# A change to a kernel

A Trainium2 kernel in raw Bass. Each change is traced through the code before it is run; then its result is given, and at the end why.

## The inputs

From the reference program:

~~~python
kernel_name = 'mk_decoder_preln_d1_seqx_r2_9a0aab'
~~~

The reference program's inputs, by name, type and shape:

~~~text
x: float32 [8, 512, 512]
ctx_1024: float32 [8, 77, 512]
L0_attn_basis_w: float32 [64, 512]
L0_attn_core: float32 [64, 64]
L0_attn_head_residual: float32 [16, 64, 64]
L0_attn_v_w: float32 [512, 512]
L0_attn_v_b: float32 [512]
L0_attn_o_w: float32 [512, 512]
L0_attn_o_b: float32 [512]
L0_xattn_Wq: float32 [512, 512]
L0_xattn_bq: float32 [512]
L0_xattn_Wk: float32 [512, 512]
L0_xattn_bk: float32 [512]
L0_xattn_Wv: float32 [512, 512]
L0_xattn_bv: float32 [512]
L0_xattn_Wo: float32 [512, 512]
L0_xattn_bo: float32 [512]
L0_ffn_router_w: float32 [8, 512]
L0_ffn_router_bias: float32 [8]
L0_ffn_sw1: float32 [512, 1024]
L0_ffn_sw3: float32 [512, 1024]
L0_ffn_sw2: float32 [1024, 512]
L0_ffn_ew1: float32 [8, 512, 512]
L0_ffn_ew2: float32 [8, 512, 512]
~~~

## The kernel

This version passes the check below. Parts that the changes do not touch are left out, as marked.

~~~python
from contextlib import ExitStack
import concourse.bass as bass
from concourse import mybir
ALU = mybir.AluOpType
ACT = mybir.ActivationFunctionType
F32 = mybir.dt.float32
F16 = mybir.dt.float16
AX_X = mybir.AxisListType.X
P = 128
B, T, C = 8, 512, 512
TT = T // P
KT = C // P
H, R, HD = 16, 64, 32
S = 77
# ... lines 15 to 17 left out
WSCALE = 32.0
# ... lines 19 to 24 left out
def wait(eng, s, value):
    if not isinstance(value, int) or value > 0:
        eng.wait_ge(s, value)
# ... lines 28 to 31 left out
def rest_jobs():
    jobs = [(2, ("yT", 0)), (2, ("yT", 1)), (3, ("yT", 2)), (3, ("yT", 3)),
            (5, ("o", 0)), (6, ("o", 1)), (7, ("o", 2)), (8, ("o", 3)),
            (9, ("ctxT", 0)), (10, ("k", 0)), (11, ("cv", 0)),
# ... lines 36 to 38 left out
    for t in range(TT):
        s = 24 + 6 * t
        places = [(0, ("cpT", 4 * t)), (0, ("cpT", 4 * t + 1)), (2, ("cpT", 4 * t + 2)), (2, ("cy", 2 * t)),
                  (3, ("cpT", 4 * t + 3)), (5, ("cy", 2 * t + 1))]
# ... lines 43 to 50 left out
AHEAD_JOBS = [(17, ("x1T", 0)), (18, ("x1T", 1)), (19, ("x1T", 2)), (20, ("x1T", 3)), (23, ("latent", 0)),
              (28, ("v", 0)), (34, ("v", 1)), (40, ("v", 2)), (46, ("v", 3)), (61, ("left", 0))]
START_JOBS = [("x1T", c) for c in range(KT)] + [("latent", 0), ("v", 0), ("left", 0), ("v", 1), ("v", 2), ("v", 3)]
K_LOW_STEP, XN2_STEP, XN3_STEP = 14, 12, 58
LN1_STEPS, XN1_STEP = (8, 9, 10, 11), 15
def build_attention(nc, sem, x, ctx_in, weights, rwT, logits, x2_dram, xn_dram, xT_dram):
    basisT, core, coreT, head_res, wvT, bv, woT, bo, xwqT, xbq, xwkT, xbk, xwvT, xbv, xwoT, xbo = weights
    with ExitStack() as keep:
        def sb(name, shape, dt):
            return keep.enter_context(nc.sbuf_tensor(name, shape, dt))
        w_names = ["wv", "wo", "xwq", "xwk", "xwv", "xwo"]
        W = {n: sb(n, [P, 2, KT, C], F16) for n in w_names}
        w_basis = sb("w_basis", [P, 2, KT, P], F16)
        head_mat = sb("head_mat", [P, H, P], F16)
# ... lines 65 to 73 stand in the diff
        neg_half = sb("neg_half", [P, TT], F32)
        router = sb("router", [P, 2, KT, NE], F16)
        with ExitStack() as prep:
            def tmp(name, shape, dt):
                return prep.enter_context(nc.sbuf_tensor(name, shape, dt))
            raw = {n: tmp("raw_" + n, [P, KT, C], F32) for n in w_names}
            raw_basis = tmp("raw_basis", [P, KT, R], F32)
            raw_router = tmp("raw_router", [P, KT, NE], F32)
            raw_heads = tmp("raw_heads", [P, H, R], F32)
# ... lines 83 to 88 stand in the diff
            w_high, w_low = sem("w_high"), sem("w_low")
            pool_made, head_step, head_high = sem("pool_made"), sem("head_step"), sem("head_high")
            bias_scaled = sem("bias_scaled")
            with nc.Block() as block:
                @block.sync
                def _(sp):
                    for half in (0, R):
                        sp.dma_start(raw_heads[half:half + R], head_res.rearrange("h r s -> r h s")).then_inc(small_loaded, 16)
                        sp.dma_start(raw_core[half:half + R, 0, :], core).then_inc(small_loaded, 16)
                        sp.dma_start(raw_core[half:half + R, 1, :], coreT).then_inc(small_loaded, 16)
                    sp.dma_start(raw_basis[:], basisT.rearrange("(a p) n -> p a n", p=P)).then_inc(small_loaded, 16)
# ... lines 100 to 107 stand in the diff
                def _(pool):
                    nc.gpsimd.memset(neg_half[:], -0.5).then_inc(pool_made, 1)
# ... lines 110 to 116 stand in the diff
                    nc.gpsimd.affine_select(out=causal[:], in_=causal[:], compare_op=ALU.is_ge, fill=-BIG, base=0,
                                            pattern=[[-1, P]], channel_multiplier=1).then_inc(pool_made, 1)
# ... lines 119 to 124 stand in the diff
                    for half in range(2):
                        nc.scalar.activation(w_basis[:, 0, :, half * R:half * R + R], raw_basis[:], ACT.Copy,
                                             scale=WSCALE).then_inc(w_high, 1)
                    nc.scalar.activation(router[:, 0], raw_router[:], ACT.Copy, scale=WSCALE).then_inc(w_high, 1)
                    act.wait_ge(head_step, 6)
                    nc.scalar.activation(head_mat[:, :, 0:R], raw_heads[:], ACT.Copy, scale=MSCALE).then_inc(head_high, 1)
                    for n in w_names:
                        act.wait_ge(w_loaded[n], 16)
                        nc.scalar.activation(W[n][:, 0], raw[n][:], ACT.Copy, scale=WSCALE).then_inc(w_high, 1)
                @block.vector
                def _(dve):
                    dve.wait_ge(small_loaded, 16 * 8)
                    nc.vector.tensor_reduce(head_sum[:], raw_heads[:].rearrange("p h s -> p s h"), AX_X,
                                            ALU.add).then_inc(head_step, 1)
                    nc.vector.tensor_tensor(core_sum[:], raw_core[:, 0], raw_core[:, 1], ALU.add).then_inc(head_step, 1)
                    dve.wait_ge(head_step, 2)
                    nc.vector.tensor_scalar(core_sum[:], core_sum[:], 0.5 / H, None, ALU.mult).then_inc(head_step, 1)
                    nc.vector.tensor_scalar(head_sum[:], head_sum[:], 1.0 / H, None, ALU.mult).then_inc(head_step, 1)
                    dve.wait_ge(head_step, 4)
                    nc.vector.tensor_tensor(shared[:], core_sum[:], head_sum[:], ALU.subtract).then_inc(head_step, 1)
                    dve.wait_ge(head_step, 5)
                    nc.vector.tensor_tensor(raw_heads[:], raw_heads[:],
                                            shared[:].unsqueeze(1).broadcast_to([P, H, R]), ALU.add).then_inc(head_step, 1)
                    for half in range(2):
                        dve.wait_ge(w_high, half + 1)
                        cols = slice(half * R, half * R + R)
                        nc.vector.scalar_tensor_tensor(w_basis[:, 1, :, cols], raw_basis[:], WSCALE,
                                                       w_basis[:, 0, :, cols], ALU.mult, ALU.subtract).then_inc(w_low, 1)
                    dve.wait_ge(w_high, 3)
                    nc.vector.scalar_tensor_tensor(router[:, 1], raw_router[:], WSCALE, router[:, 0],
                                                   ALU.mult, ALU.subtract).then_inc(w_low, 1)
                    dve.wait_ge(head_step, 6)
                    dve.wait_ge(head_high, 1)
                    nc.vector.scalar_tensor_tensor(head_mat[R:P, :, 0:R], raw_heads[R:P], MSCALE,
                                                   head_mat[R:P, :, 0:R], ALU.mult, ALU.subtract).then_inc(head_step, 1)
                    dve.wait_ge(head_step, 7)
                    nc.vector.tensor_copy(head_mat[:, :, R:P], head_mat[:, :, 0:R]).then_inc(head_step, 1)
                    for k, n in enumerate(w_names):
                        dve.wait_ge(w_high, 4 + k)
                        nc.vector.scalar_tensor_tensor(W[n][:, 1], raw[n][:], WSCALE, W[n][:, 0],
                                                       ALU.mult, ALU.subtract).then_inc(w_low, 1)
        x_in = sb("x_in", [P, TT, C], F32)
        x_res = sb("x_res", [P, TT, C], F32)
        xn = sb("xn", [P, TT, C], F32)
# ... lines 169 to 173 left out
        x1T = sb("x1T", [P, 2, KT, T], F16)
        xT = sb("xT", [P, 2, KT, T], F16)
        latents = sb("latents", [P, 2, 2, T], F16)
        values_of = sb("values_of", [P, 2, 2, TT, H, VW], F16)
        left = sb("left", [P, 2, T], F16)
        neg_max = sb("neg_max", [P, STEPS], F32)
        probs = sb("probs", [P, TT, T], F32)
        probsT = sb("probsT", [P, 4, 2, T], F16)
        sums = sb("sums", [P, 2, TT], F32)
        y = sb("y", [P, TT, C], F32)
        yT = sb("yT", [P, 2, KT, T], F16)
        qT = sb("qT", [P, 2, NG, T], F16)
        ctxT = sb("ctxT", [P, 2, KT, S], F16)
        k_sum = sb("k_sum", [P, NG, S], F32)
        k_diag = sb("k_diag", [P, 2, NG, HG * S], F16)
        c_values = sb("c_values", [S, 2, H, VW], F16)
        c_max = sb("c_max", [P, 2, H], F32)
        c_probs = sb("c_probs", [P, 2, H, S], F32)
        c_probsT = sb("c_probsT", [S, NG, 2, HG * P], F16)
        c_sums = sb("c_sums", [P, 2, H], F32)
        score_bank = [keep.enter_context(nc.psum_tensor(f"score_bank{i}", [P, 512], F32)) for i in range(2)]
        probsT_bank = [keep.enter_context(nc.psum_tensor(f"probsT_bank{i}", [P, 512], F32)) for i in range(2)]
# ... lines 196 to 198 left out
        x2_stored, xn_stored, xT_stored = sem("x2_stored"), sem("xn_stored"), sem("xT_stored")
        ln_stats, ln_moments, ln_pool, ln_scale, ln_done = (
            [sem(f"{name}{n + 1}") for n in range(3)] for name in ("ln_stats", "ln_moments", "ln_pool", "ln_scale", "ln_done"))
        stores_passed = sem("stores_passed")
        ones_set = sem("ones_set")
# ... lines 204 to 214 stand in the diff
        def of_batch(v, b, names):
            return v[b] if isinstance(b, int) else v[bass.ds(b, 1)].rearrange(f"o {names} -> (o {names.split()[0]}) " + " ".join(names.split()[1:]))
        def low(out, in_, scale, high):
            return nc.vector.scalar_tensor_tensor(out, in_, scale, high, ALU.mult, ALU.subtract)
        def jobs_of(heads, rest, ahead):
            steps = {k: [] for k in range(H * TT)}
# ... lines 221 to 226 left out
            if heads:
                for h in range(1, H):
# ... lines 229 to 232 left out
        class Turn:
            def __init__(self, b, parity, heads, rest, ahead, jobs_before, high_before):
# ... lines 235 to 241 left out
                self.g = b * (H * TT)
            def number(self, job):
                return self.order.index(job)
            def done(self, job):
                return self.jobs + self.number(job) + 1
# ... lines 247 to 253 left out
        def turns(eng, body):
# ... lines 255 to 259 left out
            with eng.Fori(0, (B - 2) // 2) as i:
                for k in range(2):
                    done = i * 2 + k
# ... lines 263 to 269 left out
        class Start:
# ... lines 271 to 274 left out
            number, done, high, bank, bank_free = Turn.number, Turn.done, Turn.high, Turn.bank, Turn.bank_free
        start = Start()
        with nc.Block() as block:
            @block.sync
            def _(sp):
# ... lines 280 to 283 left out
                def body(t):
                    b = t.b
                    if t.ahead:
                        prev = start.done(("x1T", KT - 1)) if isinstance(b, int) else None
                        sp.wait_ge(job_ready, prev if prev is not None else t.jobs)
                        load_x(b + 1)
                    if t.rest:
# ... lines 291 to 294 left out
                        sp.wait_ge(job_done, t.done(("xo", TT - 1)))
                        sp.dma_start(of_batch(x2_v, b - 1, "p a c"), x_res[:]).then_inc(x2_stored, 16)
                        sp.wait_ge(ln_done[2], b * TT)
                        sp.dma_start(of_batch(xn_v, b - 1, "p a c"), xn[:]).then_inc(xn_stored, 16)
                        sp.wait_ge(job_done, t.done(("x3T", KT - 1)))
# ... lines 300 to 305 left out
            def _(pool):
# ... lines 307 to 310 left out
                for parity in range(2):
                    nc.gpsimd.memset(values_of[:, parity, 0, :, :, HD:VW], WSCALE).then_inc(ones_set, 1)
                nc.gpsimd.memset(c_values[:, 0, :, HD:VW], WSCALE).then_inc(ones_set, 1)
                def scale_of(n, i):
                    wait_apart(pool, ln_moments[n], i * TT + TT, pool_waits)
                    nc.gpsimd.tensor_scalar(rstd[:, n], moments[:, n, :, 1], 1.0, EPS, ALU.mult, ALU.add).then_inc(ln_pool[n], 1)
                    pool.wait_ge(ln_pool[n], i * 3 + 1)
                    nc.gpsimd.tensor_tensor(rstd[:, n], rstd[:, n], neg_half[:], ALU.pow).then_inc(ln_pool[n], 1)
                    pool.wait_ge(ln_pool[n], i * 3 + 2)
# ... lines 320 to 335 stand in the diff
                        scale_of(1, b - 1)
                    if t.ahead:
                        scale_of(0, b + 1)
                    if t.rest:
# ... lines 340 to 347 stand in the diff
            def _(act):
                def copy_high(out, in_, scale=1.0):
                    return nc.scalar.activation(out, in_, ACT.Copy, scale=scale)
                def job(t, name, i):
                    if name in UNSPLIT:
# ... lines 353 to 357 left out
                    act.wait_ge(job_ready, t.done((name, i)))
                    src = t.bank((name, i))
                    if name == "latent":
                        ins = copy_high(t.next_latent[:, 0], src[:], 0.25 / WSCALE)
                    elif name == "v":
                        ins = copy_high(t.next_values[:, 0, i, :, 0:HD], src[:].rearrange("p (h d) -> p h d", h=H))
                    elif name == "left":
                        ins = copy_high(left[:, i % 2], src[:], 0.5 / 16)
                    elif name == "x1T":
                        ins = copy_high(x1T[:, 0, i], src[:])
# ... lines 368 to 375 left out
                    elif name == "ctxT":
                        ins = copy_high(ctxT[:, 0], src[:, 0:KT * S].rearrange("p (c s) -> p c s", c=KT))
                    elif name == "cv":
                        ins = copy_high(c_values[:, 0, :, 0:HD], src[0:S].rearrange("p (h d) -> p h d", h=H))
# ... lines 380 to 384 left out
                def after_job(t, name, i):
                    if name == "k":
                        act.wait_ge(job_done, t.done((name, i)))
                        for j in range(HG):
                            rows = slice(j * HD, j * HD + HD)
                            copy_high(k_diag[rows, 0, :, j * S:j * S + S], k_sum[rows]).then_inc(k_high, 1)
                    if name == "cs" and i % NG == NG - 1:
                        act.wait_ge(job_done, t.done((name, i)))
                        tile = i // NG
                        nc.scalar.activation(c_probs[:, tile % 2], c_probs[:, tile % 2], ACT.Exp, scale=XSCALE).then_inc(c_exp_done, 1)
                def probs_high(t, j):
                    n = (j % TT + 1) * P
                    act.wait_ge(pT_ready, t.g + j + 1)
                    if j >= 4:
                        act.wait_ge(y_ready, t.g + j - 3)
# ... lines 400 to 420 left out
            def _(dve):
                def moments_of(n, i, tile, src):
                    nc.vector.bn_stats(stats[:, n, tile], src[:, tile]).then_inc(ln_stats[n], 1)
                    for done in ([tile - 1] if tile > 0 else []) + ([tile] if tile == TT - 1 else []):
                        wait_apart(dve, ln_stats[n], i * TT + done + 1, dve_waits)
                        nc.vector.bn_aggr(moments[:, n, done], stats[:, n, done]).then_inc(ln_moments[n], 1)
                def normalise(n, i, out, src):
                    dve.wait_ge(ln_scale[n], i + 1)
                    for tile in range(TT):
                        nc.vector.tensor_scalar(out[:, tile], src[:, tile], rstd[:, n, tile:tile + 1], shift[:, n, tile:tile + 1],
                                                ALU.mult, ALU.add).then_inc(ln_done[n], 1)
# ... lines 432 to 435 left out
                def first_half(t, name, i):
                    if name == "cs":
                        dve.wait_ge(job_ready, t.done((name, i)))
                        scores, top = cross_scores(t.bank((name, i)), i)
                        nc.vector.tensor_reduce(top, scores, AX_X, ALU.max).then_inc(c_max_done, 1)
                    if name == "cy":
                        dve.wait_ge(job_ready, t.done((name, i)))
                        heads, total = cross_heads(t.bank((name, i)), i)
                        nc.vector.reciprocal(total, heads[:, :, HD]).then_inc(c_sums_done, 1)
                def job(t, name, i):
# ... lines 446 to 448 left out
                    elif name in UNSPLIT:
                        dve.wait_ge(job_ready, t.done((name, i)))
# ... lines 451 to 477 left out
                    elif name == "cs":
                        tile, m = i // NG, i % NG
                        scores, top = cross_scores(src, i)
                        dve.wait_ge(c_max_done, (t.b - 1) * (TT * NG) + i + 1)
# ... lines 482 to 485 left out
                    elif name == "cy":
                        tile, half = i // 2, i % 2
                        heads, total = cross_heads(src, i)
                        dve.wait_ge(c_sums_done, (t.b - 1) * (2 * TT) + i + 1)
# ... lines 490 to 495 left out
                    elif name == "logits":
                        at = (t.b - 1) * TT
                        dst = logits[:, at:at + TT] if isinstance(t.b, int) else logits[:, bass.ds(at, TT)]
                        ins = nc.vector.tensor_scalar(dst, src[:, 0:TT * NE].rearrange("p (t e) -> p t e", t=TT), 1.0 / WSCALE, None,
                                                      ALU.mult)
                    ins.then_inc(job_done, 1)
                    if name == "k":
                        wait_apart(dve, job_done, t.done((name, i)), dve_waits)
                def between(t, k):
                    for name, i in t.steps.get(k - 1, []):
                        if name in ("o", "xo"):
                            wait_apart(dve, job_done, t.done((name, i)), dve_waits)
                            moments_of(1 if name == "o" else 2, t.b - 1, i, x_res)
                    if t.rest and k == K_LOW_STEP:
                        for j in range(HG):
                            dve.wait_ge(k_high, (t.b - 1) * HG + j + 1)
                            rows = slice(j * HD, j * HD + HD)
                            nc.vector.tensor_tensor(k_diag[rows, 1, :, j * S:j * S + S], k_sum[rows],
                                                    k_diag[rows, 0, :, j * S:j * S + S], ALU.subtract).then_inc(k_low, 1)
                    if t.rest and k == XN2_STEP:
                        dve.wait_ge(stores_passed, t.b)
                        normalise(1, t.b - 1, xn, x_res)
                    if t.rest and k == XN3_STEP:
                        normalise(2, t.b - 1, xn, x_res)
# ... lines 520 to 527 left out
                    nc.vector.tensor_reduce(neg_max[:, k % STEPS:k % STEPS + 1], score_bank[k % 2][:, 0:n], AX_X, ALU.max,
                                            negate=True).then_inc(max_done, 1)
                def probs_low(t, j):
                    n = (j % TT + 1) * P
                    dve.wait_ge(pT_high, t.g + j + 1)
                    nc.vector.tensor_tensor(probsT[:, j % 4, 1, 0:n], probsT_bank[j % 2][:, 0:n], probsT[:, j % 4, 0, 0:n],
# ... lines 534 to 541 stand in the diff
                def head_out(t, h):
                    src = y_bank[:, 0:TT * VW].rearrange("p (t d) -> p t d", t=TT)
                    dve.wait_ge(sums_done, t.b * H + h + 1)
                    nc.vector.tensor_tensor(y[:, :, h * HD:h * HD + HD], src[:, :, 0:HD],
                                            sums[:, h % 2].unsqueeze(2).broadcast_to([P, TT, HD]), ALU.mult).then_inc(y_normed, 1)
                def body(t):
                    for k in range(H * TT + 5):
                        jobs = t.steps.get(k - 1, [])
                        whole = next((n for n, j in enumerate(jobs) if j[0] in ("cs", "cy")), len(jobs))
# ... lines 551 to 556 left out
                        if t.heads and k < H * TT:
# ... lines 558 to 562 left out
                        if t.heads and 2 <= k < H * TT + 2:
# ... lines 564 to 566 left out
                    dve.wait_ge(x_loaded, 16)
                    moments_of(0, 0, tile, x_in)
                normalise(0, 0, x_in, x_in)
                for j in START_JOBS:
                    job(start, *j)
# ... lines 572 to 586 stand in the diff
                def transposes(out, src, c):
                    for tile in range(TT):
                        last = nc.tensor.transpose(out[:, tile * P:tile * P + P], src[:, tile, c * P:c * P + P], ident[:])
                    return last
                def job(t, name, i):
                    out = t.bank((name, i))
                    b = t.b
                    wait(pe, job_done, t.bank_free((name, i)))
                    if name == "x1T":
                        pe.wait_ge(ln_done[0], (b + 1) * TT + TT)
                        ins = transposes(out, x_in, i)
                    elif name == "latent":
                        pe.wait_ge(job_done, t.done(("x1T", KT - 1)))
# ... lines 600 to 606 stand in the diff
                        of_head = t.next_latent if i == 0 else t.latent
# ... lines 608 to 614 stand in the diff
                        ins = rows_times(out[:], yT, i, "wo")
                    elif name == "ctxT":
                        pe.wait_ge(ctx_loaded, b * 16)
                        for c in range(KT):
                            ins = nc.tensor.transpose(out[:, c * S:c * S + S], ctx_sb[:, c * P:c * P + P], ident[0:S, 0:S])
                    elif name == "k":
                        pe.wait_ge(job_done, t.done(("ctxT", 0)))
# ... lines 622 to 629 stand in the diff
                    elif name == "q":
                        pe.wait_ge(job_done, t.done(("x2T", KT - 1)))
                        ins = columns_times(out[:], "xwq", i, xT)
                    elif name == "cs":
                        tile, m = i // NG, i % NG
                        if i == 0:
                            pe.wait_ge(job_done, t.done(("q", NG - 1)))
                            pe.wait_ge(k_low, b * HG)
                        ts = slice(tile * P, tile * P + P)
                        ins = product(out[:, 0:HG * S], lambda c: qT[:, 0, m, ts], lambda c: qT[:, 1, m, ts],
                                      lambda c: k_diag[:, 0, m], lambda c: k_diag[:, 1, m], n=1)
                    elif name == "cpT":
                        tile, m = i // NG, i % NG
                        pe.wait_ge(c_exp_done, (b - 1) * TT + tile + 1)
                        for h in range(HG):
                            ins = nc.tensor.transpose(out[0:S, h * P:h * P + P], c_probs[:, tile % 2, m * HG + h], ident[:])
                    elif name == "cy":
                        tile, half = i // 2, i % 2
                        pe.wait_ge(job_done, t.done(("cpT", tile * NG + half * 2 + 1)))
                        for n in range(8):
                            m, h = half * 2 + n // HG, n % HG
                            o = out[:, n * VW:n * VW + VW]
                            ph = c_probsT[:, m, 0, h * P:h * P + P]
                            pl = c_probsT[:, m, 1, h * P:h * P + P]
                            hh = m * HG + h
                            nc.tensor.matmul(o, ph, c_values[:, 0, hh, :], start=True, stop=False)
# ... lines 656 to 662 stand in the diff
                        ins = rows_times(out[:], yT, i, "xwo")
                    elif name == "logits":
                        pe.wait_ge(job_done, t.done(("x3T", KT - 1)))
                        for tile in range(TT):
                            ts = slice(tile * P, tile * P + P)
                            ins = product(out[:, tile * NE:tile * NE + NE], lambda c: xT[:, 0, c, ts], lambda c: xT[:, 1, c, ts],
                                          lambda c: router[:, 0, c], lambda c: router[:, 1, c])
                    ins.then_inc(job_ready, 1)
                def score_tile(t, k):
                    tile, h = k % TT, k // TT
                    n = (tile + 1) * P
                    if tile == 0 and h > 0:
                        pe.wait_ge(job_done, t.done(("left", h)))
                    wait(pe, exp_done, t.g + (k - 1 if k >= 2 else 0))
# ... lines 677 to 681 left out
                def transpose_tile(t, j):
                    tile = j % TT
                    pe.wait_ge(exp_done, t.g + j + 1)
                    wait(pe, pT_low, t.g + (j - 1 if j >= 2 else 0))
                    for u in range(tile + 1):
                        last = nc.tensor.transpose(probsT_bank[j % 2][:, u * P:u * P + P], probs[:, tile, u * P:u * P + P], ident[:])
                    last.then_inc(pT_ready, 1)
                def values_tile(t, j):
                    tile, h = j % TT, j // TT
                    pe.wait_ge(pT_low, t.g + j + 1)
                    if tile == 0:
                        wait(pe, y_normed, t.b * H + h)
                    out = y_bank[:, tile * VW:(tile + 1) * VW]
                    for u in range(tile + 1):
# ... lines 696 to 699 left out
                        last = nc.tensor.matmul(out, pl, t.values[:, 0, u, h, :], start=False, stop=(u == tile))
                    last.then_inc(y_ready, 1)
                def body(t):
                    if t.heads:
                        pe.wait_ge(job_done, t.jobs)
# ... lines 705 to 719 left out
FT = F // P
N = B * T
# ... lines 722 to 726 left out
def build_ffn(nc, sem, logits, x2_dram, out, r_bias, sw1, sw3, sw2, ew1, ew2, constants, xn_dram, xT_dram, slot_dram):
    with ExitStack() as keep:
        def sb(name, shape, dt):
            return keep.enter_context(nc.sbuf_tensor(name, shape, dt))
# ... lines 731 to 742 left out
        bank = [keep.enter_context(nc.psum_tensor(f"ffn_bank{i}", [P, 512], F32)) for i in range(8)]
# ... lines 744 to 749 left out
        with ExitStack() as inner:
# ... lines 751 to 787 left out
            with nc.Block() as block:
                @block.scalar
                def _(act):
                    nc.scalar.activation(score, logits[:], ACT.Sigmoid).then_inc(sig, 1)
                    pieces = [(w, a) for w in range(3) for a in range(2)]
                    for n, (w, a) in enumerate(pieces):
                        act.wait_ge(sw_loaded[n], 16)
                        dst = (w1[:, 0, 2 * a:2 * a + 2], w3[:, 0, 2 * a:2 * a + 2], w2[:, 0, 4 * a:4 * a + 4])[w]
                        nc.scalar.activation(dst, raw_sw[n].rearrange("p (a c) -> p a c", c=dst.shape[2]), ACT.Copy,
                                             scale=WSCALE).then_inc(sw_high, 1)
                @block.sync
                def _(sp):
                    sp.dma_start(consts[:], constants.broadcast_to([P, constants.shape[1]])).then_inc(const_loaded, 16)
                    sp.dma_start(bias_row[:], r_bias.rearrange("(a n) -> a n", a=1).broadcast_to([P, NE])).then_inc(const_loaded, 16)
# ... lines 802 to 815 left out
                def _(pool):
# ... lines 817 to 825 left out
                    def split_shared(n):
# ... lines 827 to 830 left out
                        nc.gpsimd.tensor_scalar(src, src, WSCALE, 0.0, ALU.mult, ALU.add).then_inc(sw_scaled, 1)
                        pool.wait_ge(sw_scaled, n + 1)
                        nc.gpsimd.tensor_tensor(lo, src, hi, ALU.subtract).then_inc(sw_low, 1)
# ... lines 834 to 903 left out
        with ExitStack() as scope:
# ... lines 905 to 911 left out
            with nc.Block() as block:
# ... lines 913 to 925 left out
                def _(pool):
# ... lines 927 to 931 left out
                    for n, m in enumerate(early):
# ... lines 933 to 938 left out
                        nc.gpsimd.tensor_scalar(raw_tile, raw_tile, WSCALE, 0.0, ALU.mult, ALU.add).then_inc(mat_step, 1)
# ... lines 940 to 942 left out
                        nc.gpsimd.tensor_tensor(experts[:, m, 1], raw_tile, experts[:, m, 0], ALU.subtract).then_inc(mat_done, 1)
                    pool.wait_ge(rows_placed, 16 * TOPK * TILES)
                @block.scalar
                def _(act):
# ... lines 947 to 949 left out
                    def group(g):
                        for f in range(FT):
                            i = g * FT + f
                            act.wait_ge(h_ready, i * 2 + 1)
                            wait(act, g_low, i - 1)
                            nc.scalar.activation(gate[:, f % 2], bank[f % 2][:], ACT.Silu, scale=1.0 / WSCALE).then_inc(silu_done, 1)
                            if f == 0:
                                wait(act, o_ready, g * TT)
# ... lines 958 to 964 left out
                def _(dve):
                    def low(i, f):
                        dve.wait_ge(g_high, i + 1)
                        nc.vector.tensor_tensor(gT[:, 1, f], gate[:, f % 2], gT[:, 0, f], ALU.subtract).then_inc(g_low, 1)
                    def group(g):
                        for f in range(FT):
# ... lines 971 to 973 left out
                            nc.vector.scalar_tensor_tensor(gate[:, f % 2], bank[2 + f % 2][:], 1.0 / WSCALE, gate[:, f % 2],
                                                           ALU.mult, ALU.mult).then_inc(g_done, 1)
# ... lines 976 to 979 left out
                        for t in range(TT):
                            dve.wait_ge(o_ready, g * TT + t + 1)
                            nc.vector.scalar_tensor_tensor(x_tiles[:, t], bank[4 + t][:], 1.0 / WSCALE, x_tiles[:, t],
                                                           ALU.mult, ALU.add).then_inc(o_done, 1)
# ... lines 984 to 987 left out
                def _(pe):
                    def group(i, k):
# ... lines 990 to 993 left out
                        def hidden(out_bank, w, f):
                            fs = slice(f * P, f * P + P)
                            for c in range(KT):
                                nc.tensor.matmul(out_bank, w[:, 0, c, fs], xt(0, c), start=(c == 0), stop=False)
                                nc.tensor.matmul(out_bank, w[:, 0, c, fs], xt(1, c), start=False, stop=False)
                                last = nc.tensor.matmul(out_bank, w[:, 1, c, fs], xt(0, c), start=False, stop=(c == KT - 1))
                            last.then_inc(h_ready, 1)
                        for f in range(FT):
                            n = g * FT + f
                            wait(pe, silu_done, n - 1)
                            hidden(bank[f % 2][:], w1, f)
                            wait(pe, g_done, n - 1)
                            hidden(bank[2 + f % 2][:], w3, f)
                        wait(pe, o_done, g * TT)
                        for f in range(FT):
                            pe.wait_ge(g_low, g * FT + f + 1)
                            for t in range(TT):
                                ts = slice(t * P, t * P + P)
                                nc.tensor.matmul(bank[4 + t][:], gT[:, 0, f, ts], w2[:, 0, f], start=(f == 0), stop=False)
                                nc.tensor.matmul(bank[4 + t][:], gT[:, 0, f, ts], w2[:, 1, f], start=False, stop=False)
                                last = nc.tensor.matmul(bank[4 + t][:], gT[:, 1, f, ts], w2[:, 0, f], start=False, stop=(f == FT - 1))
                                if f == FT - 1:
                                    last.then_inc(o_ready, 1)
# ... lines 1017 to 1024 left out
def build_routed(nc, sem, keep, experts, tile_expert, bank, matrix, out, xn_dram, slot_dram, w1, w3, w2, gT):
    with ExitStack() as scope:
# ... lines 1027 to 1038 left out
        ident = scope.enter_context(nc.sbuf_tensor("r_ident", [P, P], F32))
# ... lines 1040 to 1047 left out
        y_ready, y_done = sem("r_y_ready"), sem("r_y_done")
# ... lines 1049 to 1061 left out
        with nc.Block() as block:
            @block.sync
            def _(sp):
# ... lines 1065 to 1067 left out
                def body(i, k):
                    q = i * 8 + k
                    wait(sp, added, q * 16 - 7 * 16)
# ... lines 1071 to 1074 left out
            def _(pool):
# ... lines 1076 to 1079 left out
                def gather(i, k):
                    i, k = i + k // 8, k % 8
                    q = i * 8 + k
                    wait(pool, xT_ready, q - RING + 1)
# ... lines 1084 to 1087 left out
                def add(i, k):
                    q = i * 8 + k
                    wait(pool, added, q * 16)
# ... lines 1091 to 1174 left out
            def _(pe):
                def x_transposes(i, k):
# ... lines 1177 to 1180 left out
                    for c in range(KT):
                        last = nc.tensor.transpose(bank[k % 2][:, c * P:c * P + P], xg[k][:, c * P:c * P + P], ident[:])
                    last.then_inc(xT_ready, 1)
                def h_transposes(i, k):
# ... lines 1185 to 1188 left out
                    for c in range(KT):
                        last = nc.tensor.transpose(bank[4 + k % 2][:, c * P:c * P + P], h_sb[k % 2][:, c * P:c * P + P], ident[:])
# ... lines 1191 to 1193 left out
                def expert_product(e, bank_, lhs, second):
                    def w(h, c):
                        return experts[:, bass.ds(e * 2 + second, 1), h, c].rearrange("p o n -> p (o n)")
                    for c in range(KT):
                        nc.tensor.matmul(bank_[:], lhs[:, 0, c], w(0, c), start=(c == 0), stop=False)
                        nc.tensor.matmul(bank_[:], lhs[:, 0, c], w(1, c), start=False, stop=False)
                        last = nc.tensor.matmul(bank_[:], lhs[:, 1, c], w(0, c), start=False, stop=(c == KT - 1))
# ... lines 1201 to 1234 left out
def build_program(nc, out, in_x, in_ctx, in_basisT, in_core, in_coreT, in_head_res, in_wvT, in_bv, in_woT, in_bo, in_xwqT,
                  in_xbq, in_xwkT, in_xbk, in_xwvT, in_xbv, in_xwoT, in_xbo, in_rwT, in_r_bias, in_sw1, in_sw3, in_sw2,
                  in_ew1, in_ew2, in_constants):
    with ExitStack() as ctx:
        def sem(name):
            return ctx.enter_context(nc.semaphore(name))
        x2 = nc.dram_tensor("x2", (N, C), F32, kind="Internal").ap()
        xn = nc.dram_tensor("xn3", (N + P, C), F32, kind="Internal").ap()
        xT = nc.dram_tensor("xn3_transposed", (B, P, 2 * KT * T), F16, kind="Internal").ap()
        logits = ctx.enter_context(nc.sbuf_tensor("logits", [P, TILES, NE], F32))
# ... lines 1245 to 1273 left out
~~~

## The check

Each version is built for the chip and then run in the instruction-level simulator with its race detector on. The run must end, and the outputs must be finite and agree with the reference within bounds. A version can fail by a data race, a semaphore race, a deadlock, NaN or inf, wrong values, a read of memory that it has not written, or a refusal by the build. The simulator fills memory that was never written with NaN and refuses most reads of bytes that still belong to an earlier tile. The race detector takes semaphore waits and drains, with what follows from them, as order. Queue order serves between TensorE's matmuls and transposes, except in the row-tile case below; on another engine it does not order a compute instruction's write after an earlier compute instruction's read, whatever the distance. It also counts as data races, when nothing orders them, two engines on one PSUM bank and 32-partition quadrant, reads included; two matmuls from different row tiles of one tiling mode into one bank and quadrant; and two Pool instructions in which different Q7 cores both read or both write the same 16 partitions, the cores being counted from each operand's start partition. A wait on an engine's compute instruction covers its earlier compute instructions. Most reads of SBUF or PSUM bytes last written under another tensor's name are refused, padding included.

## Change 1, to the kernel above

~~~diff
--- before.py
+++ after.py
@@ -65,9 +65,9 @@
         ident = sb("ident", [P, P], F32)
         big_ident = sb("big_ident", [P, P], F16)
         causal = sb("causal", [P, P], F16)
-        vb_row = sb("vb_row", [P, C], F32)
+        value_bias = sb("value_bias", [P, 2, C], F16)
+        first_rows = sb("first_rows", [P, P], F16)
         ob_row = sb("ob_row", [P, C], F32)
-        xvb_row = sb("xvb_row", [P, C], F32)
         xob_row = sb("xob_row", [P, C], F32)
         q_bias = sb("q_bias", [P, NG], F32)
         k_bias = sb("k_bias", [P, NG], F32)
@@ -83,6 +83,7 @@
             raw_core = tmp("raw_core", [P, 2, R], F32)
             head_sum = tmp("head_sum", [P, R], F32)
             core_sum = tmp("core_sum", [P, R], F32)
+            raw_bias = tmp("raw_bias", [P, 2, C], F32)
             shared = tmp("shared", [P, R], F32)
             w_loaded = {n: sem("loaded_" + n) for n in w_names}
             small_loaded, bias_loaded = sem("small_loaded"), sem("bias_loaded")
@@ -100,8 +101,8 @@
                     sp.dma_start(raw_router[:], rwT.rearrange("(a p) n -> p a n", p=P)).then_inc(small_loaded, 16)
                     for n, src in zip(w_names, (wvT, woT, xwqT, xwkT, xwvT, xwoT)):
                         sp.dma_start(raw[n][:], src.rearrange("(a p) n -> p a n", p=P)).then_inc(w_loaded[n], 16)
-                    for dst, src in ((vb_row, bv), (ob_row, bo), (xvb_row, xbv), (xob_row, xbo)):
-                        sp.dma_start(dst[:], src.rearrange("(a n) -> a n", a=1).broadcast_to([P, C])).then_inc(bias_loaded, 16)
+                    for dst, src in ((raw_bias[:, 0], bv), (ob_row[:], bo), (raw_bias[:, 1], xbv), (xob_row[:], xbo)):
+                        sp.dma_start(dst, src.rearrange("(a n) -> a n", a=1).broadcast_to([P, C])).then_inc(bias_loaded, 16)
                     for dst, src in ((q_bias, xbq), (k_bias, xbk)):
                         sp.dma_start(dst[:], src).then_inc(bias_loaded, 16)
                 @block.gpsimd
@@ -110,7 +111,11 @@
                     nc.gpsimd.memset(ident[:], 0.0).then_inc(pool_made, 1)
                     nc.gpsimd.memset(big_ident[:], 0.0).then_inc(pool_made, 1)
                     nc.gpsimd.memset(causal[:], 0.0).then_inc(pool_made, 1)
-                    pool.wait_ge(pool_made, 4)
+                    nc.gpsimd.memset(first_rows[:], 0.0).then_inc(pool_made, 1)
+                    pool.wait_ge(pool_made, 5)
+                    for row in (0, R):
+                        nc.gpsimd.memset(first_rows[row:row + 1], 1.0).then_inc(pool_made, 1)
+                    pool.wait_ge(pool_made, 7)
                     for t, value in ((ident, 1.0), (big_ident, BIG)):
                         nc.gpsimd.affine_select(out=t[:], in_=t[:], compare_op=ALU.not_equal, fill=value, base=0,
                                                 pattern=[[-1, P]], channel_multiplier=1).then_inc(pool_made, 1)
@@ -119,6 +124,11 @@
                     pool.wait_ge(bias_loaded, 16 * 6)
                     for t in (q_bias, k_bias):
                         nc.gpsimd.tensor_scalar(t[:], t[:], WSCALE, None, ALU.mult).then_inc(bias_scaled, 1)
+                    nc.gpsimd.tensor_scalar(raw_bias[:], raw_bias[:], WSCALE, 0.0, ALU.mult, ALU.add).then_inc(bias_scaled, 1)
+                    pool.wait_ge(bias_scaled, 3)
+                    nc.gpsimd.tensor_copy(value_bias[:], raw_bias[:]).then_inc(bias_scaled, 1)
+                    pool.wait_ge(bias_scaled, 4)
+                    nc.gpsimd.tensor_tensor(value_bias[R:P], raw_bias[R:P], value_bias[R:P], ALU.subtract).then_inc(bias_scaled, 1)
                 @block.scalar
                 def _(act):
                     act.wait_ge(small_loaded, 16 * 8)
@@ -204,11 +214,11 @@
         dve_waits, pool_waits = sem("dve_waits"), sem("pool_waits")
         scores_ready, max_done, exp_done = sem("scores_ready"), sem("max_done"), sem("exp_done")
         pT_ready, pT_high, pT_low = sem("pT_ready"), sem("pT_high"), sem("pT_low")
-        y_ready, sums_done, y_normed, y_biased = sem("y_ready"), sem("sums_done"), sem("y_normed"), sem("y_biased")
+        y_ready, sums_done, y_normed = sem("y_ready"), sem("sums_done"), sem("y_normed")
         job_ready, job_high, job_done = sem("job_ready"), sem("job_high"), sem("job_done")
         res_biased, x1_biased = sem("res_biased"), sem("x1_biased")
         k_high, k_low = sem("k_high"), sem("k_low")
-        c_max_done, c_exp_done, c_sums_done, cy_biased = sem("c_max_done"), sem("c_exp_done"), sem("c_sums_done"), sem("cy_biased")
+        c_max_done, c_exp_done, c_sums_done = sem("c_max_done"), sem("c_exp_done"), sem("c_sums_done")
         x_v = x.rearrange("b (a p) c -> b p a c", p=P)
         x2_v = x2_dram.rearrange("(b a p) c -> b p a c", p=P, a=TT)
         xn_v = xn_dram[0:B * T].rearrange("(b a p) c -> b p a c", p=P, a=TT)
@@ -320,16 +330,10 @@
                     nc.gpsimd.tensor_tensor(shift[:, n], moments[:, n, :, 0], rstd[:, n], ALU.mult).then_inc(ln_pool[n], 1)
                     wait_apart(pool, ln_pool[n], i * 3 + 3, pool_waits)
                     nc.gpsimd.tensor_scalar(shift[:, n], shift[:, n], -1.0, 0.0, ALU.mult, ALU.add).then_inc(ln_scale[n], 1)
-                def add_cross_bias(t, tile):
-                    pool.wait_ge(job_done, t.done(("cy", tile * 2 + 1)))
-                    nc.gpsimd.tensor_tensor(xn[:, tile], xn[:, tile], xvb_row[:], ALU.add).then_inc(cy_biased, 1)
                 scale_of(0, 0)
                 def body(t):
                     b = t.b
                     if t.rest:
-                        pool.wait_ge(y_normed, b * H)
-                        for tile in range(TT):
-                            nc.gpsimd.tensor_tensor(y[:, tile], y[:, tile], vb_row[:], ALU.add).then_inc(y_biased, 1)
                         pool.wait_ge(res_loaded, b * 16)
                         for tile in range(TT):
                             nc.gpsimd.tensor_tensor(x_res[:, tile], x_res[:, tile], ob_row[:], ALU.add).then_inc(res_biased, 1)
@@ -340,8 +344,6 @@
                         pool.wait_ge(ln_done[1], b * TT)
                         for tile in range(TT):
                             nc.gpsimd.tensor_tensor(x_res[:, tile], x_res[:, tile], xob_row[:], ALU.add).then_inc(x1_biased, 1)
-                        for tile in range(TT):
-                            add_cross_bias(t, tile)
                         scale_of(2, b - 1)
                 turns(pool, body)
             @block.scalar
@@ -534,8 +536,6 @@
                                             ALU.subtract).then_inc(pT_low, 1)
                 def head_sums(t, h):
                     i = t.b * H + h
-                    if h == 0:
-                        wait(dve, y_biased, t.b * TT)
                     dve.wait_ge(y_ready, (i + 1) * TT)
                     src = y_bank[:, 0:TT * VW].rearrange("p (t d) -> p t d", t=TT)
                     nc.vector.reciprocal(sums[:, h % 2], src[:, :, HD]).then_inc(sums_done, 1)
@@ -572,15 +572,16 @@
                 turns(dve, body)
             @block.tensor
             def _(pe):
-                def product(out, left_high, left_low, right_high, right_low, n=KT):
+                def product(out, left_high, left_low, right_high, right_low, n=KT, more=False):
                     for c in range(n):
                         nc.tensor.matmul(out, left_high(c), right_high(c), start=(c == 0), stop=False)
                         nc.tensor.matmul(out, left_high(c), right_low(c), start=False, stop=False)
-                        last = nc.tensor.matmul(out, left_low(c), right_high(c), start=False, stop=(c == n - 1))
+                        last = nc.tensor.matmul(out, left_low(c), right_high(c), start=False, stop=(c == n - 1 and not more))
                     return last
-                def rows_times(out, src, tile, w):
+                def rows_times(out, src, tile, w, more=False):
                     ts = slice(tile * P, tile * P + P)
-                    return product(out, lambda c: src[:, 0, c, ts], lambda c: src[:, 1, c, ts], lambda c: W[w][:, 0, c], lambda c: W[w][:, 1, c])
+                    return product(out, lambda c: src[:, 0, c, ts], lambda c: src[:, 1, c, ts], lambda c: W[w][:, 0, c], lambda c: W[w][:, 1, c],
+                                   more=more)
                 def columns_times(out, w, m, right, n=None):
                     ms = slice(m * P, m * P + P)
                     return product(out, lambda c: W[w][:, 0, c, ms], lambda c: W[w][:, 1, c, ms], lambda c: right[:, 0, c], lambda c: right[:, 1, c])
@@ -600,7 +601,8 @@
                         ins = product(out[:], lambda c: w_basis[:, 0, c], lambda c: w_basis[:, 1, c],
                                       lambda c: x1T[:, 0, c], lambda c: x1T[:, 1, c])
                     elif name == "v":
-                        ins = rows_times(out[:], x1T, i, "wv")
+                        rows_times(out[:], x1T, i, "wv", more=True)
+                        ins = nc.tensor.matmul(out[:], first_rows[:], value_bias[:, 0], start=False, stop=True)
                     elif name == "left":
                         if i == 0:
                             pe.wait_ge(job_done, t.done(("latent", 0)))
@@ -608,7 +610,7 @@
                         nc.tensor.matmul(out[:], head_mat[:, i, :], of_head[:, 0], start=True, stop=False)
                         ins = nc.tensor.matmul(out[:], head_mat[:, i, :], of_head[:, 1], start=False, stop=True)
                     elif name == "yT":
-                        pe.wait_ge(y_biased, b * TT)
+                        pe.wait_ge(y_normed, b * H)
                         ins = transposes(out, y, i)
                     elif name == "o":
                         pe.wait_ge(job_done, t.done(("yT", KT - 1)))
@@ -622,8 +624,9 @@
                         for m in range(NG):
                             ins = columns_times(out[:, m * S:m * S + S], "xwk", m, ctxT)
                     elif name == "cv":
-                        ins = product(out[0:S], lambda c: ctxT[:, 0, c], lambda c: ctxT[:, 1, c],
-                                      lambda c: W["xwv"][:, 0, c], lambda c: W["xwv"][:, 1, c])
+                        product(out[0:S], lambda c: ctxT[:, 0, c], lambda c: ctxT[:, 1, c],
+                                lambda c: W["xwv"][:, 0, c], lambda c: W["xwv"][:, 1, c], more=True)
+                        ins = nc.tensor.matmul(out[0:S], first_rows[:, 0:S], value_bias[:, 1], start=False, stop=True)
                     elif name in ("x2T", "x3T"):
                         pe.wait_ge(ln_done[1 if name == "x2T" else 2], b * TT)
                         ins = transposes(out, xn, i)
@@ -656,7 +659,7 @@
                             nc.tensor.matmul(o[:, 0:HD], ph, c_values[:, 1, hh, 0:HD], start=False, stop=False)
                             ins = nc.tensor.matmul(o, pl, c_values[:, 0, hh, :], start=False, stop=True)
                     elif name == "y2T":
-                        pe.wait_ge(cy_biased, b * TT)
+                        pe.wait_ge(job_done, t.done(("cy", 2 * TT - 1)))
                         ins = transposes(out, xn, i)
                     elif name == "xo":
                         pe.wait_ge(job_done, t.done(("y2T", KT - 1)))
~~~

### Trace

1. Hunks in order.
 - Keep buffers: `vb_row` and `xvb_row` (fp32) go; `value_bias` [P,2,C] F16 and `first_rows` [P,P] F16 arrive.
 - Prep buffer: `raw_bias` [P,2,C] F32.
 - Sync: two of the four bias loads now land in `raw_bias[:, 0]` and `raw_bias[:, 1]`; still on `bias_loaded`.
 - Pool prep: three more memsets, waits `pool_made` 5 and 7.
 - Pool prep: scale, copy and subtract for the biases, on `bias_scaled`.
 - Semaphores `y_biased` and `cy_biased` go.
 - Pool main: the adds into `y` and `xn` go, with their waits.
 - DVE `head_sums`: the `y_biased` wait goes.
 - PE: `product`/`rows_times` get `more`; `v` and `cv` end with one extra matmul; `yT` waits on `y_normed`, `y2T` on `job_done`.

2. Space. Keep changes by -2048 -2048 +2048 +256 bytes per partition, so it shrinks. Prep grows by 4096 bytes, and it lives only before `x_in`, `xn`, `probs` and the other large tiles are allocated. No pressure from this.

3. Bias loads. Is the count still right? Four loads plus `q_bias` and `k_bias` make six, and Pool waits `bias_loaded, 16 * 6`. Each half of `raw_bias` is a [P, C] view fed by a [P, C] broadcast source. Only the full 96 satisfies the wait, which by the Trainium skill's DMA page is when all the data has landed.

4. `first_rows`. Before `pool.wait_ge(pool_made, 5)` the increments are `neg_half`, `ident`, `big_ident`, `causal`, `first_rows`: exactly five. The memset of `first_rows[64:65]` is counted from start partition 64, so core 0 writes bytes that core 4 zeroed. The skill's GPSIMD page warns that queue order does not separate the cores. The wait at 5 stands between them, so that hazard is closed. Rows 0 and 64 lie in different partition groups. The wait at 7 precedes `affine_select`, which touches only `ident`, `big_ident` and `causal`. The result is 1.0 in rows 0 and 64, zero elsewhere, over all 128 columns.

5. `value_bias`. `bias_scaled` reaches 1 and 2 from the q and k scalings and 3 from the in-place multiply of `raw_bias`; `pool.wait_ge(bias_scaled, 3)` therefore needs that multiply. The copy to F16 makes 4, and it is waited for. Then `value_bias[R:P] = raw_bias[R:P] - value_bias[R:P]` runs with all operands starting at 64. Cores 0 to 3 now read and write what cores 4 to 7 read and wrote in the copy; `pool.wait_ge(bias_scaled, 4)` orders both. All operands are SBUF, and fp32 minus F16 on Pool is the form `experts[:, m, 1]` already uses. Rows 0..63 hold high(32b), rows 64..127 hold 32b - high, all finite.

6. Does anything use `value_bias` before it is complete? Its readers are the `v` and `cv` matmuls in the next `nc.Block()`. The last increment, 5, has no printed waiter, so the order rests on the end of the prep Block, as it does for the scaled `k_bias`, the `w_low` products and `ident`. Nothing in prep reads it outside Pool.

7. The `v` product. K is 128 and M is 128, N 512 F16: one bank. `product(..., more=True)` issues 12 matmuls, start only at c = 0, and stop False even at c = 3. The thirteenth has start=False, so it adds where the bits are set, over the same 512 columns. It contributes row 0 plus row 64: high + low = 32b. Is the scale that of the bank? `x1T` is copied at scale 1 and `W["wv"]` at WSCALE 32, so the bank holds 32v. It becomes 32(v + b), and `values_of[..., HD:VW]` is WSCALE. Dividing by the reciprocal of column HD gives the weighted mean of v, plus b: the bias formerly added after normalisation.

8. The `cv` product. `first_rows[:, 0:S]` gives M = 77 and the output is `out[0:S]`, the same partitions and columns as the product before it; K stays 128, so no row tile changes. `c_values[:, 0, :, HD:VW]` is WSCALE as well, so the normalised `cy` carries `xbv` with weight one. The high copy reads `src[0:S]` after `job_ready`, and `ins` is now the added matmul, so the increment covers the full sum.

9. `yT`. It now waits `y_normed, b * H`. `head_out` increments `y_normed` once per head, 16 per batch, only on DVE. For b = 1 the value 16 is met by head 15 of batch 0; a middle b = 4 needs 64; the last, b = 8, needs 128. Pool no longer writes `y`, so DVE's write is the only producer. No new cycle: DVE's last heads of the earlier turn need none of the later turn's `yT` jobs, and `values_tile` already waits `t.b * H + h` at tile 0.

10. Removed `y_biased` wait in `head_sums`: does it leave head 0 of batch b free to overwrite `y` while `yT` still reads it? The removed wait covered Pool, not PE's transposes. The `yT` jobs sit at steps 2, 2, 3, 3, and each is evacuated by a DVE `job`, whose reads wait on `job_high`, which ScalarE raises after its own wait on `job_ready`. Before `head_out` of head 0, `dve.wait_ge(y_ready, (i + 1) * TT)` needs `values_tile` j = 3 on PE. That needs `pT_low` past j = 3, while DVE handles probabilities under `2 <= k`, hence step 5 for j = 3. The `yT` reads at step 3 come earlier in PE's queue, and a wait on PE's instruction covers earlier ones. The exact body order is left out, but the step numbers leave room.

11. `y2T`. `t.done(("cy", 7))` is the count after the last cross tile. DVE's job finishes with `ins.then_inc(job_done, 1)`, so all eight `cy` writes of `xn` are covered. The old path waited for the same jobs through Pool, so this wait cannot ask for more.

12. Pool's lost waits: `y_normed` and `job_done` for `cy`. After removal Pool goes to `res_loaded, b * 16` before touching `x_res`, and `ln_done[1]` before `xob_row`. `scale_of(2, b - 1)` waits `ln_moments[2]`, issued by DVE after the previous batch's `normalise(2)` reads of `rstd` and `shift`; overwriting them stays ordered. `normalise(2)` writes `xn` after `ln_scale[2]`, which follows the `xo` jobs, whose `job_ready` follows the `y2T` reads on PE. That chain never ran through `cy_biased`.

13. Weighing. No fault was followed to a failure. The riskiest new access is the in-place Pool subtract on partitions 64 to 127 by other cores; `pool.wait_ge(bias_scaled, 4)` closes it. Second is `y` reuse without `y_biased`, closed by the `y_ready` wait. Some loop order is out of view, which leaves a small doubt. The forecast is that the check is passed.

Verdict before the run: it passes the check (chance of passing: 90 in 100).

### Result

The version passed the check.

## Why change 1 passed

A near version failed with a data race:

~~~text
RaceCondition: Serialization hazard (Pool instruction with Q7 core 0 writing SBUF partitions 64-79 then Pool instruction with Q7 core 4 writing SBUF partitions 64-79): the earlier instruction is Pool instruction #11 and engine Pool is only synchronized with Pool instructions through #9 when the current instruction issues; two Q7 cores both reading, or both writing, the same 16 SBUF partitions at the same time can corrupt data and hang the Pool engine (seen on trn2 hardware). Make the Pool engine wait for the earlier instruction's completion before it issues the current one.
Earlier instruction:
[cut]
~~~

From that version to this one:

~~~diff
--- before.py
+++ after.py
@@ -116,4 +116,5 @@
                     for row in (0, R):
                         nc.gpsimd.memset(first_rows[row:row + 1], 1.0).then_inc(pool_made, 1)
+                    pool.wait_ge(pool_made, 7)
                     for t, value in ((ident, 1.0), (big_ident, BIG)):
                         nc.gpsimd.affine_select(out=t[:], in_=t[:], compare_op=ALU.not_equal, fill=value, base=0,
~~~

The near version breaks at the new pair of one-row memsets, `nc.gpsimd.memset(first_rows[row:row + 1], 1.0)`. For `row` = R = 64 the cores are counted from the operand's start partition, so Q7 core 0 writes in partitions 64-79. The next Pool instruction is `affine_select` on `ident`, which starts at partition 0, so core 4 writes partitions 64-79 there. The buffers differ, but the checker's rule, stated in the check and in the message, goes by partitions rather than bytes: two cores both writing the same 16 need a completion wait between them.

`pool.wait_ge(pool_made, 7)` is that wait. Five memsets come before the first wait and two row memsets follow, so only all seven completions meet it. The near version lacks just this line and fails with core 0, then core 4, on partitions 64-79. Its "synchronized with Pool instructions through #9" fits `pool.wait_ge(pool_made, 5)`. Instruction #11 is likely the row-64 memset and the later one likely the first `affine_select`; the printed part names no operands.

The later start-64 instruction, the `value_bias[R:P]` subtract, meets the same rule after the full `tensor_copy`; `pool.wait_ge(bias_scaled, 4)` stands between them. That wait's removal is not run.

The trace in hindsight. The forecast was right. One slip was found: step 7 says "Dividing by the reciprocal of column HD", where `head_out` multiplies by that reciprocal; its conclusion on the bias stands. Step 4 decided the core question only in part: it closed the pair before the row-64 memset with the wait at 5, and counted the five increments before that wait correctly. For the pair after it, however, it noted that the wait at 7 precedes `affine_select` but gave only that this "touches only `ident`, `big_ident` and `causal`", which does not address a hazard that goes by partitions. Step 13 therefore ranked the subtract as riskiest and did not name the wait at 7. Step 5 closed the subtract soundly. Step 6 rested on the end of the prep Block, and step 10 on a loop order that is left out. The pass settles both for the simulator only; runs on a chip are not run.

To carry over. When a Pool instruction starting at a partition other than 0 is added, check the Pool instructions before and after it for a completion wait or a drain in between wherever different Q7 cores, counted from each operand's start, both read, or both write, the same 16 partitions, even in different buffers.
